# A change to a kernel

A Trainium2 kernel in Tile for eight cores. Each change is traced through the code before it is run; then its result is given, and at the end why.

## The inputs

From the reference program:

~~~python
kernel_name = 'mk_macaron_d1_jaxref_r8_867f2d'
_drawn_inputs = setup_float32
def setup_float32(seed: int=0):
    np.random.seed(seed)
    _w = jnp.asarray
    def _L0_attn_setup():
        import jax, jax.numpy as jnp
        import numpy as np
        B, L, D = (2, 256, 128)
        H, HD = (16, 64)
        LD = 32
        key = jax.random.key(0)
        ks = jax.random.split(key, 6)
        s = lambda fan_in: 1.0 / np.sqrt(fan_in)
        x_bld = jax.random.normal(ks[0], (B, L, D), dtype=jnp.float32)
        Wq = jax.random.normal(ks[1], (D, H, HD), dtype=jnp.float32) * s(D)
        Wkv_down = jax.random.normal(ks[2], (D, LD), dtype=jnp.float32) * s(D)
        Wk_up = jax.random.normal(ks[3], (LD, H, HD), dtype=jnp.float32) * s(LD)
        Wv_up = jax.random.normal(ks[4], (LD, H, HD), dtype=jnp.float32) * s(LD)
        Wout = jax.random.normal(ks[5], (H, HD, D), dtype=jnp.float32) * s(H * HD)
        return {'x_bld': x_bld, 'Wq': Wq, 'Wkv_down': Wkv_down, 'Wk_up': Wk_up, 'Wv_up': Wv_up, 'Wout': Wout}
    _L0_attn_in = _L0_attn_setup()
    def _L0_ffn_setup():
        import jax, jax.numpy as jnp
        import numpy as np
        INT4_QMAX = 7.0
        def simulate_quantize_int4(w):
            scale = jnp.max(jnp.abs(w)) / INT4_QMAX
            q = jnp.clip(jnp.round(w / scale), -8.0, 7.0)
            return q * scale
        key = jax.random.key(0)
        k_x, k_w, k_bias, k_a, k_b = jax.random.split(key, 5)
        d_in, features, rank = (128, 128, 16)
        x = jax.random.normal(k_x, (4, 1024, d_in), dtype=jnp.float32)
        kernel = jax.random.normal(k_w, (d_in, features), dtype=jnp.float32)
        bias = jax.random.normal(k_bias, (features,), dtype=jnp.float32)
        a = jax.random.normal(k_a, (d_in, rank), dtype=jnp.float32) * (1.0 / np.sqrt(d_in))
        b = jax.random.normal(k_b, (rank, features), dtype=jnp.float32) * 0.01
        return {'x': x, 'kernel': kernel, 'bias': bias, 'a': a, 'b': b}
    _L0_ffn_in = _L0_ffn_setup()
    _d = {'L0_attn_x_bld': _L0_attn_in['x_bld'], 'L0_attn_Wq': _L0_attn_in['Wq'], 'L0_attn_Wkv_down': _L0_attn_in['Wkv_down'], 'L0_attn_Wk_up': _L0_attn_in['Wk_up'], 'L0_attn_Wv_up': _L0_attn_in['Wv_up'], 'L0_attn_Wout': _L0_attn_in['Wout'], 'L0_ffn_kernel': _L0_ffn_in['kernel'], 'L0_ffn_bias': _L0_ffn_in['bias'], 'L0_ffn_a': _L0_ffn_in['a'], 'L0_ffn_b': _L0_ffn_in['b']}
    _x0 = _d['L0_attn_x_bld']
    _d['L0_attn_x_bld'] = jax.random.normal(jax.random.fold_in(jax.random.key(0), 1), (16, 512, 128), dtype=_x0.dtype)
    del _x0
    return _d
def setup_float32(seed=0):
    import zlib
    import numpy as np
    out = dict(_drawn_inputs(seed))
    spreads = {}
    factors = {'L0_ffn_a': 8.0, 'L0_ffn_b': 8.0}
    for name, (base, spread) in spreads.items():
        noise = np.random.default_rng([zlib.crc32(name.encode()), seed]).standard_normal(out[name].shape)
        drawn = base * np.exp(spread * noise) if base else spread * noise
        out[name] = jnp.asarray(drawn.astype(out[name].dtype))
    for name, factor in factors.items():
        out[name] = (out[name] * factor).astype(out[name].dtype)
    return out
def setup_inputs():
    return {k: jnp.asarray(v).astype(jnp.bfloat16) for k, v in setup_float32(0).items()}
~~~

## The kernel

This version passes the check below.

~~~python
import concourse.bass as bass
from concourse import mybir
from concourse.libnrt import PhysicalAddress, get_dma_mask_from_physical, logical_to_physical_core_id
BF = mybir.dt.bfloat16
F32 = mybir.dt.float32
ALU = mybir.AluOpType
ACTF = mybir.ActivationFunctionType
AX = mybir.AxisListType
NT = 8
MAGIC = 12582912.0
R7 = 0.14285714924335479736328125
def input_shard_spec():
    return {"L0_attn_x_bld": (("core_a", "core_b", "hbm"), None, None)}
def kernel(tc, ins, outs):
    nc = tc.nc
    out = outs[0]
    x = ins["L0_attn_x_bld"]
    Wq, Wkv = ins["L0_attn_Wq"], ins["L0_attn_Wkv_down"]
    Wk, Wv, Wo = ins["L0_attn_Wk_up"], ins["L0_attn_Wv_up"], ins["L0_attn_Wout"]
    kern, bias, la, lb = ins["L0_ffn_kernel"], ins["L0_ffn_bias"], ins["L0_ffn_a"], ins["L0_ffn_b"]
    V, S, G, PE = nc.vector, nc.scalar, nc.gpsimd, nc.tensor
    with tc.sbuf_pool(name="cst", bufs=1) as cst, \
         tc.sbuf_pool(name="wk", bufs=2) as wk, \
         tc.sbuf_pool(name="pp", bufs=6) as pp, \
         tc.psum_pool(name="ps", bufs=2) as ps, \
         tc.psum_pool(name="py", bufs=2) as py, \
         tc.psum_pool(name="pm", bufs=2) as pm:
        def m_tile(shape, dt, name):
            return pm.tile(shape, dt, name=name, tag="m")
        x_sb = cst.tile([128, NT, 128], BF, name="x_sb")
        xv = x.rearrange("b (t p) d -> p (b t) d", p=128)
        kern_sb = cst.tile([128, 128], BF, name="kern_sb")
        wq_sb = cst.tile([128, 8, 128], BF, name="wq_sb")
        wk_sb = cst.tile([32, 8, 128], BF, name="wk_sb")
        a_sb = cst.tile([128, 16], BF, name="a_sb")
        b_sb = cst.tile([16, 128], BF, name="b_sb")
        wkv_sb = cst.tile([128, 32], BF, name="wkv_sb")
        bias_bc = cst.tile([128, 128], BF, name="bias_bc")
        wv_sb = cst.tile([32, 8, 128], BF, name="wv_sb")
        wo_sb = cst.tile([128, 8, 128], BF, name="wo_sb")
        nc.sync.dma_start(out=kern_sb[:], in_=kern[:, :])
        S.dma_start(out=x_sb[:, 0:4, :], in_=xv[:, 0:4, :])
        nc.sync.dma_start(out=a_sb[:], in_=la[:, :])
        S.dma_start(out=wk_sb[:], in_=Wk.rearrange("c (p two) k -> c p (two k)", two=2))
        S.preload_act_table_set("natural_log_exp_and_others")
        nc.sync.dma_start(out=b_sb[:], in_=lb[:, :])
        nc.sync.dma_start(out=wq_sb[:], in_=Wq.rearrange("d (p two) k -> d p (two k)", two=2))
        nc.sync.dma_start(out=wkv_sb[:], in_=Wkv[:, :])
        nc.sync.dma_start(out=bias_bc[:], in_=bias.rearrange("(o f) -> o f", o=1).to_broadcast((128, 128)))
        nc.sync.dma_start(out=x_sb[:, 4:8, :], in_=xv[:, 4:8, :])
        nc.sync.dma_start(out=wv_sb[:], in_=Wv.rearrange("c (p two) k -> c p (two k)", two=2))
        nc.sync.dma_start(out=wo_sb[:], in_=Wo.rearrange("(p two) k o -> (two k) p o", two=2))
        ones = cst.tile([128, 128], BF, name="ones")
        ident = cst.tile([128, 128], BF, name="ident")
        cen = cst.tile([128, 128], BF, name="cen")
        wkT = cst.tile([128, 8, 2, 32], BF, name="wkT")
        wkvZ = cst.tile([128, 640], BF, name="wkvZ")
        eps = cst.tile([128, 1], F32, name="eps")
        mhalf = cst.tile([128, 4], F32, name="mhalf")
        v1 = cst.tile([128, NT, 33], BF, name="v1")
        wvT = cst.tile([128, 8, 128], BF, name="wvT")
        recv = cst.tile([128, 8, NT, 128], BF, name="recv")
        warm = cst.tile([128, 512], BF, name="warm")
        V.memset(warm[:], 0.0)
        V.memset(ones[:], 1.0)
        G.memset(cen[:], -1.0 / 128)
        G.affine_select(out=ident[:], in_=ones[:], pattern=[[-1, 128]], base=0, channel_multiplier=1,
                        compare_op=ALU.is_equal, fill=0.0)
        G.affine_select(out=cen[:], in_=cen[:], pattern=[[-1, 128]], base=0, channel_multiplier=1,
                        compare_op=ALU.not_equal, fill=127.0 / 128)
        V.memset(wkT[:], 0.0)
        V.memset(wkvZ[:], 0.0)
        V.memset(eps[:], 1e-5)
        V.memset(v1[:], 1.0)
        V.memset(mhalf[:], -0.5)
        G.memset(wvT[:], 0.0)
        G.memset(recv[:, :, 6:8, :], 0.0)
        x1 = cst.tile([128, NT, 128], BF, name="x1")
        xpb = cst.tile([128, NT, 128], F32, name="xpb")
        x1nT = cst.tile([128, NT, 128], BF, name="x1nT")
        xT = cst.tile([128, NT, 128], BF, name="xT")
        latZ = cst.tile([128, NT, 4, 128], BF, name="latZ")
        lat4 = cst.tile([128, 4, 128], BF, name="lat4")
        wkv4 = cst.tile([128, 4, 32], BF, name="wkv4")
        G.memset(latZ[:, 4:8, :, :], 0.0)
        qT = cst.tile([128, 2, 4, 512], BF, name="qT")
        r_all = cst.tile([128, NT, 16], F32, name="r_all")
        weff = cst.tile([128, 128], BF, name="weff")
        wc = cst.tile([128, 128], BF, name="wc")
        hb = cst.tile([128, 128], BF, name="hb")
        wqk = cst.tile([128, 4, 128], BF, name="wqk")
        wvo = cst.tile([128, 4, 128], BF, name="wvo")
        yn_all = cst.tile([128, NT, 4, 4, 32], BF, name="yn_all")
        osb = cst.tile([128, NT, 128], BF, name="osb")
        def small(n):
            return cst.tile([128, 1], F32, name=n)
        def warm_up(n, cols=512):
            for _ in range(n):
                pz = py.tile([128, 512], F32, name="pz", tag="y")
                PE.matmul(pz[:, 0:cols], warm[:, 0:128], warm[:, 0:cols], start=True, stop=True)
        def stats(src, n, mv):
            st = wk.tile([128, 4, 6], F32, name="st")
            for i in range(n):
                V.bn_stats(out=st[:, i, :], in_=src[:, i, :])
            for i in range(n):
                V.bn_aggr(out=mv[:, i, :], in_=st[:, i, :])
        def rstd(mv, n, on_act):
            ve = wk.tile([128, 4], F32, name="ve")
            rs = wk.tile([128, 4], F32, name="rs")
            if on_act:
                S.activation(ve[:, 0:n], mv[:, 0:n, 1], ACTF.Ln, bias=eps[:])
                S.activation(rs[:, 0:n], ve[:, 0:n], ACTF.Exp, scale=-0.5)
            else:
                G.tensor_scalar(out=ve[:, 0:n], in0=mv[:, 0:n, 1], scalar1=1e-5, scalar2=None, op0=ALU.add)
                G.tensor_tensor(out=rs[:, 0:n], in0=ve[:, 0:n], in1=mhalf[:, 0:n], op=ALU.pow)
            return rs
        def new_mv():
            return wk.tile([128, 4, 2], F32, name="mv")
        def norm(src, mv, rs, i, dst):
            V.tensor_scalar(out=dst, in0=src, scalar1=mv[:, i, 0:1], scalar2=rs[:, i:i + 1],
                            op0=ALU.subtract, op1=ALU.mult)
        def ffn_psum(t, w, xt):
            pf = m_tile([128, 128], F32, "pf")
            PE.matmul(pf[:], xt, w[:], start=True, stop=True)
            return pf
        def put_x1(t, pf, rs):
            V.scalar_tensor_tensor(out=x1[:, t, :], in0=pf[:], scalar=rs, in1=xpb[:, t, :], op0=ALU.mult, op1=ALU.add)
        def q_psum(t):
            pq = m_tile([128, 4, 128], F32, "pq")
            for g in range(4):
                PE.matmul(pq[:, g, :], wqk[:, g, :], x1nT[:, t, :], start=(g == 0), stop=(g == 3), skip_group_check=True)
            return pq
        def lat_psum(t):
            pl = m_tile([128, 4, 128], F32, "pl")
            for j in range(4):
                PE.matmul(pl[:, j, :], wkvZ[:, j * 128:j * 128 + 128], x1nT[:, t, :], start=(j == 0), stop=(j == 3),
                          skip_group_check=True)
            return pl
        def v_proj(t):
            pvv = m_tile([128, 32], F32, "pvv")
            PE.matmul(pvv[:], x1nT[:, t, :], wkv_sb[:], start=True, stop=True)
            V.tensor_copy(v1[:, t, 0:32], pvv[:])
        def q_cols(t):
            return qT[:, t // 4, :, (t % 4) * 128:(t % 4) * 128 + 128]
        def bias_add(t0, n):
            G.tensor_tensor(out=xpb[:, t0:t0 + n, :], in0=x_sb[:, t0:t0 + n, :],
                            in1=hb[:].unsqueeze(1).to_broadcast((128, n, 128)), op=ALU.add)
        def weights_vo():
            pv = m_tile([128, 8, 32], BF, "pv")
            for i in range(8):
                PE.transpose(pv[:, i, :], wv_sb[:, i, :], ident[0:32, 0:32])
            for par in range(2):
                for hh in range(2):
                    V.tensor_copy(
                        wvT[hh * 64:hh * 64 + 64, par::2, par * 64 + hh * 32:par * 64 + hh * 32 + 32],
                        pv[hh * 64:hh * 64 + 64, par::2, :])
            yield
            po = m_tile([128, 4, 128], F32, "po")
            for i in range(8):
                PE.matmul(po[:, i // 2, :], wvT[:, i, :], wo_sb[:, i, :], start=(i == 0), stop=(i == 7),
                          skip_group_check=True)
            V.tensor_copy(wvo[:], po[:])
            yield
        def front1(t0):
            ts = slice(t0, t0 + 2)
            c0 = (t0 - 4) * 128
            pf = m_tile([128, 2, 128], F32, "pf2")
            for i in range(2):
                PE.matmul(pf[:, i, :], xT[:, t0 + i, :], wc[:], start=(i == 0), stop=(i == 1), skip_group_check=True)
            for i in range(2):
                put_x1(t0 + i, pf[:, i, :], rs4[:, t0 - 4 + i:t0 - 3 + i])
            yield
            mv = new_mv()
            stats(x1[:, ts, :], 2, mv)
            rs = rstd(mv, 2, False)
            yield
            yield
            xn = wk.tile([128, 2, 128], BF, name="xn4")
            for i in range(2):
                norm(x1[:, t0 + i, :], mv, rs, i, xn[:, i, :])
            yield
            pt2 = m_tile([128, 2, 128], BF, "pt2")
            for i in range(2):
                PE.transpose(pt2[:, i, :], xn[:, i, :], ident[:])
            V.tensor_copy(x1nT[:, ts, :], pt2[:])
            yield
            xf = x1nT[:, ts, :].rearrange("p t c -> p (t c)")
            pl = m_tile([128, 2, 128], F32, "pl4")
            PE.matmul(pl[:], wkv4[:].rearrange("p r c -> p (r c)"), xf, start=True, stop=True)
            V.tensor_copy(lat4[:, t0 - 4:t0 - 2, :], pl[:])
            for j in range(4):
                nc.sync.dma_start(out=latZ[32 * j:32 * j + 32, ts, j, :], in_=lat4[32 * j:32 * j + 32, t0 - 4:t0 - 2, :])
            yield
            for g in range(0, 4, 2):
                pq = m_tile([128, 2, 256], F32, "pq4")
                for i in range(2):
                    PE.matmul(pq[:, i, :], wqk[:, g + i, :], xf, start=(i == 0), stop=(i == 1), skip_group_check=True)
                V.tensor_copy(qT[:, 1, g:g + 2, c0:c0 + 256], pq[:])
                yield
            pvv = m_tile([128, 2, 32], F32, "pvv4")
            for i in range(2):
                PE.matmul(pvv[:, i, :], x1nT[:, t0 + i, :], wkv_sb[:], start=(i == 0), stop=(i == 1), skip_group_check=True)
            V.tensor_copy(v1[:, ts, 0:32], pvv[:])
            yield
        def tail(t, yn, last):
            pt = m_tile([128, 4, 128], BF, "pty")
            for g in range(4):
                PE.transpose(pt[:, g, :], yn[:, g, :, :].rearrange("p a c -> p (a c)"), ident[:])
            ynT = wk.tile([128, 4, 128], BF, name="ynT")
            V.tensor_copy(ynT[:], pt[:])
            yield
            po = m_tile([128, 128], F32, "pox")
            for g in range(4):
                PE.matmul(po[:], ynT[:, g, :], wvo[:, g, :], start=(g == 0), stop=(g == 3))
            x2 = wk.tile([128, 1, 128], BF, name="x2")
            V.tensor_tensor(out=x2[:, 0, :], in0=po[:], in1=x1[:, t, :], op=ALU.add)
            mv = new_mv()
            stats(x2, 1, mv)
            rs = rstd(mv, 1, last)
            yield
            x2b = wk.tile([128, 128], F32, name="x2b")
            pt3 = m_tile([128, 128], BF, "pt3")
            PE.transpose(pt3[:], x2[:, 0, :], ident[:])
            xT3 = wk.tile([128, 128], BF, name="xT3")
            V.tensor_copy(xT3[:], pt3[:])
            (V if last else G).tensor_tensor(out=x2b[:], in0=x2[:, 0, :], in1=hb[:], op=ALU.add)
            yield
            pf = ffn_psum(t, wc, xT3[:])
            V.scalar_tensor_tensor(out=osb[:, t, :], in0=pf[:], scalar=rs[:, 0:1], in1=x2b[:], op0=ALU.mult, op1=ALU.add)
            yield
        chunks = []
        for t in range(NT):
            for jp in range(2):
                kbs = [t % 4] + list(range(t % 4))
                for i, kb in enumerate(kbs):
                    chunks.append((t // 4, t % 4, jp, kb, i == 0, i == len(kbs) - 1))
        state = {}
        def emit_S(c):
            b, qt, jp, kb, first, last = c
            s = ps.tile([128, 2, 4, 128], F32, name="s")
            for jj in range(2):
                PE.matmul(s[:, jj, :, :], latZ[:, b * 4 + kb, jp * 2 + jj, :],
                          qT[:, b, :, qt * 128:qt * 128 + 128], start=True, stop=True)
            p = pp.tile([128, 2, 4, 128], BF, name="p")
            S.activation(p[:], s[:], ACTF.Exp, scale=0.125)
            if kb == qt:
                G.affine_select(out=p[:], in_=p[:], pattern=[[0, 8], [1, 128]], base=0, channel_multiplier=-1,
                                compare_op=ALU.is_ge, fill=0.0)
            return p
        def emit_AV(c, p):
            b, qt, jp, kb, first, last = c
            t = b * 4 + qt
            if first:
                state["y", t, jp] = py.tile([128, 4, 2, 33], F32, name="y")
            y, yn = state["y", t, jp], yn_all[:, t, :, :, :]
            for g in range(4):
                for jj in range(2):
                    PE.matmul(y[:, g, jj, :], p[:, jj, g, :], v1[:, b * 4 + kb, :],
                              start=first and g == 0 and jj == 0, stop=last and g == 3 and jj == 1,
                              skip_group_check=True)
            if last:
                rr = r_all[:, t, jp * 8:jp * 8 + 8].rearrange("p (g j) -> p g j", g=4)
                V.reciprocal(rr, y[:, :, :, 32])
                V.tensor_tensor(out=yn[:, :, jp * 2:jp * 2 + 2, :], in0=y[:, :, :, 0:32],
                                in1=rr.unsqueeze(3).to_broadcast((128, 4, 2, 32)), op=ALU.mult)
                if jp == 1:
                    tails.append((t, tail(t, yn, t == NT - 1)))
        fronts, tails = [], []
        def step(q):
            while q:
                if next(q[0][1], 0) == 0:
                    t = q.pop(0)[0]
                    if q is tails:
                        finished(t)
                    continue
                return True
            return False
        ov = out.rearrange("(r b) (t p) d -> p r (b t) d", r=8, p=128)
        def broadcast(i, t0, n):
            inc = cc.remote_dma_broadcast_einops(recv[:, :, t0:t0 + n, :], osb[:, t0:t0 + n, :],
                                                 remote_sem=cc.sems[i], repeat="R p t c -> S p R t c")
            cc.wait_inc(cc.sems[i], inc, acquire=[recv[:, :, t0:t0 + n, :]])
            for t in range(t0, t0 + n):
                nc.sync.dma_start(out=ov[:, :, t, :], in_=recv[:, :, t, :])
        def finished(t):
            if t == 3:
                broadcast(0, 0, 4)
            if t == 5:
                broadcast(1, 4, 2)
        with tc.collective(replica_groups=[list(range(8))], shared_outs=[recv[:]], sems=4) as cc:
          with tc.manual_schedule(engines={mybir.EngineType.PE, mybir.EngineType.Activation, mybir.EngineType.DVE}):
            amax = cst.tile([128, 1], BF, name="amax")
            warm_up(4)
            warm_up(1, 256)
            V.tensor_reduce(out=amax[:], in_=kern_sb[:], axis=AX.X, op=ALU.max, apply_absolute_value=True)
            pa = m_tile([1, 128], BF, "pa")
            PE.transpose(pa[:], amax[:], ident[:])
            gmax = cst.tile([1, 1], BF, name="gmax")
            V.tensor_reduce(out=gmax[:], in_=pa[:], axis=AX.X, op=ALU.max)
            warm_up(1)
            pg = m_tile([128, 1], F32, "pg")
            PE.matmul(pg[:], ones[0:1, :], gmax[:], start=True, stop=True)
            pat = m_tile([16, 128], BF, "pat")
            PE.transpose(pat[:], a_sb[:], ident[:])
            aT = cst.tile([16, 128], BF, name="aT")
            S.mul(aT[:], pat[:], 0.5)
            pk = ps.tile([128, 8, 32], BF, name="pk", tag="s")
            for i in range(8):
                PE.transpose(pk[:, i, :], wk_sb[:, i, :], ident[0:32, 0:32])
            S.copy(wkT[0:64, :, 0, :], pk[0:64, :, :])
            S.copy(wkT[64:128, :, 1, :], pk[64:128, :, :])
            ptx = m_tile([128, 3, 128], BF, "ptx3")
            for i in range(1, 4):
                PE.transpose(ptx[:, i - 1, :], x_sb[:, i, :], ident[:])
            warm_up(2, 256)
            rg, gm, s0, e0, e1, scale = small("rg"), small("gm"), small("s0"), small("e0"), small("e1"), small("scale")
            rinv, d0, d1, nd, hs = small("rinv"), small("d0"), small("d1"), small("nd"), small("hs")
            q0 = cst.tile([128, 128], F32, name="q0")
            q1 = cst.tile([128, 128], F32, name="q1")
            V.tensor_copy(gm[:], pg[:])
            V.reciprocal(rg[:], pg[:])
            V.tensor_scalar(out=s0[:], in0=gm[:], scalar1=R7, scalar2=None, op0=ALU.mult)
            V.tensor_scalar(out=rinv[:], in0=rg[:], scalar1=7.0, scalar2=None, op0=ALU.mult)
            V.scalar_tensor_tensor(out=e0[:], in0=s0[:], scalar=-8.0, in1=gm[:], op0=ALU.mult, op1=ALU.add)
            V.tensor_scalar(out=q0[:], in0=kern_sb[:], scalar1=rinv[:], scalar2=384.0, op0=ALU.mult, op1=ALU.add)
            V.tensor_tensor(out=e1[:], in0=e0[:], in1=s0[:], op=ALU.add)
            mv0 = new_mv()
            stats(x_sb[:, 0:1, :], 1, mv0)
            rs0 = rstd(mv0, 1, True)
            S.mul(hb[:], bias_bc[:], 0.5)
            xn0 = cst.tile([128, 128], BF, name="xn0")
            G.tensor_scalar(out=xn0[:], in0=x_sb[:, 0, :], scalar1=mv0[:, 0, 0:1], scalar2=rs0[:, 0:1],
                            op0=ALU.subtract, op1=ALU.mult)
            bias_add(0, 1)
            bias_add(1, 3)
            S.copy(xT[:, 1:4, :], ptx[:])
            wqT = cst.tile([128, 8, 128], BF, name="wqT")
            for half in range(2):
                pt = ps.tile([128, 4, 128], BF, name="ptq", tag="s")
                for i in range(4):
                    PE.transpose(pt[:, i, :], wq_sb[:, half * 4 + i, :], ident[:])
                S.copy(wqT[:, half * 4:half * 4 + 4, :], pt[:])
            V.scalar_tensor_tensor(out=scale[:], in0=e1[:], scalar=R7, in1=s0[:], op0=ALU.mult, op1=ALU.add)
            V.tensor_scalar(out=q0[:], in0=q0[:], scalar1=-384.0, scalar2=None, op0=ALU.add)
            V.scalar_tensor_tensor(out=d0[:], in0=scale[:], scalar=-8.0, in1=gm[:], op0=ALU.mult, op1=ALU.add)
            V.tensor_scalar(out=hs[:], in0=scale[:], scalar1=0.5, scalar2=None, op0=ALU.mult)
            V.tensor_tensor(out=d1[:], in0=d0[:], in1=scale[:], op=ALU.add)
            V.tensor_tensor(out=nd[:], in0=d1[:], in1=rg[:], op=ALU.mult)
            V.scalar_tensor_tensor(out=q1[:], in0=q0[:], scalar=nd[:], in1=q0[:], op0=ALU.mult, op1=ALU.add)
            warm_up(1, 256)
            pt0 = m_tile([128, 128], BF, "pt0")
            PE.transpose(pt0[:], xn0[:], ident[:])
            S.copy(xT[:, 0, :], pt0[:])
            pab = m_tile([128, 128], F32, "pab")
            PE.matmul(pab[:], aT[:], b_sb[:], start=True, stop=True)
            V.tensor_scalar(out=q1[:], in0=q1[:], scalar1=MAGIC, scalar2=-MAGIC, op0=ALU.add, op1=ALU.add)
            V.tensor_scalar(out=q1[:], in0=q1[:], scalar1=-8.0, scalar2=7.0, op0=ALU.max, op1=ALU.min)
            pw = ps.tile([128, 8, 64], F32, name="pw", tag="s")
            for i in range(8):
                PE.matmul(pw[:, i, :], wqT[:, i, :], wkT[:, i, :, :], start=(i == 0), stop=(i == 7), skip_group_check=True)
            S.copy(wqk[:], pw[:].rearrange("p (g i) c -> p g (i c)", g=4))
            V.scalar_tensor_tensor(out=weff[:], in0=q1[:], scalar=hs[:], in1=pab[:], op0=ALU.mult, op1=ALU.add)
            warm_up(2, 128)
            pf0 = ffn_psum(0, weff, xT[:, 0, :])
            pc = m_tile([128, 128], F32, "pc")
            PE.matmul(pc[:], cen[:], weff[:], start=True, stop=True)
            warm_up(3, 256)
            S.copy(wc[:], pc[:])
            mv1 = new_mv()
            st1 = wk.tile([128, 4, 6], F32, name="st")
            V.bn_stats(out=st1[:, 0, :], in_=x_sb[:, 1, :])
            V.bn_stats(out=st1[:, 1, :], in_=x_sb[:, 2, :])
            V.tensor_tensor(out=x1[:, 0, :], in0=pf0[:], in1=xpb[:, 0, :], op=ALU.add)
            V.bn_stats(out=st1[:, 2, :], in_=x_sb[:, 3, :])
            mva = new_mv()
            st2 = wk.tile([128, 4, 6], F32, name="st")
            V.bn_stats(out=st2[:, 0, :], in_=x1[:, 0, :])
            V.bn_aggr(out=mv1[:, 0, :], in_=st1[:, 0, :])
            V.bn_aggr(out=mva[:, 0, :], in_=st2[:, 0, :])
            V.bn_aggr(out=mv1[:, 1, :], in_=st1[:, 1, :])
            V.bn_aggr(out=mv1[:, 2, :], in_=st1[:, 2, :])
            mv4 = cst.tile([128, 4, 2], F32, name="mv4")
            st4 = cst.tile([128, 4, 6], F32, name="st4")
            rsa = rstd(mva, 1, True)
            rs1 = rstd(mv1, 3, True)
            pf = py.tile([128, 3, 128], F32, name="pf123", tag="y")
            for i in range(3):
                PE.matmul(pf[:, i, :], xT[:, 1 + i, :], wc[:], start=(i == 0), stop=(i == 2), skip_group_check=True)
            ptx4 = ps.tile([128, 4, 128], BF, name="ptx4", tag="s")
            for i in range(4):
                PE.transpose(ptx4[:, i, :], x_sb[:, 4 + i, :], ident[:])
            warm_up(3, 256)
            V.tensor_copy(wkvZ[:].rearrange("p (r z) -> p r z", z=160)[:, :, 0:32],
                          wkv_sb[:].unsqueeze(1).to_broadcast((128, 4, 32)))
            xn2 = cst.tile([128, 4, 128], BF, name="xn2")
            norm(x1[:, 0, :], mva, rsa, 0, xn2[:, 0, :])
            put_x1(1, pf[:, 0, :], rs1[:, 0:1])
            mvb = new_mv()
            stats(x1[:, 1:2, :], 1, mvb)
            pt2 = m_tile([128, 128], BF, "pt2")
            PE.transpose(pt2[:], xn2[:, 0, :], ident[:])
            warm_up(2, 256)
            S.copy(x1nT[:, 0, :], pt2[:])
            put_x1(2, pf[:, 1, :], rs1[:, 1:2])
            pqs = [m_tile([128, 2, 128], F32, "pqs") for _ in range(2)]
            for g in range(4):
                PE.matmul(pqs[g // 2][:, g % 2, :], wqk[:, g, :], x1nT[:, 0, :],
                          start=(g % 2 == 0), stop=(g % 2 == 1), skip_group_check=True)
            pls = [ps.tile([128, 2, 128], F32, name="pls", tag="s") for _ in range(2)]
            for j in range(4):
                PE.matmul(pls[j // 2][:, j % 2, :], wkvZ[:, j * 128:j * 128 + 128], x1nT[:, 0, :],
                          start=(j % 2 == 0), stop=(j % 2 == 1), skip_group_check=True)
            warm_up(3, 256)
            S.copy(q_cols(0)[:, 0:2, :], pqs[0][:])
            V.tensor_copy(q_cols(0)[:, 2:4, :], pqs[1][:])
            S.copy(latZ[:, 0, 0:2, :], pls[0][:])
            V.tensor_copy(latZ[:, 0, 2:4, :], pls[1][:])
            rsb = rstd(mvb, 1, True)
            norm(x1[:, 1, :], mvb, rsb, 0, xn2[:, 1, :])
            p_0 = emit_S(chunks[0])
            pt2 = py.tile([128, 128], BF, name="pt2b", tag="y")
            PE.transpose(pt2[:], xn2[:, 1, :], ident[:])
            V.tensor_copy(x1nT[:, 1, :], pt2[:])
            put_x1(3, pf[:, 2, :], rs1[:, 2:3])
            mvc = new_mv()
            stats(x1[:, 2:4, :], 2, mvc)
            rsc = rstd(mvc, 2, False)
            pq = m_tile([128, 4, 128], F32, "pq")
            for g in range(4):
                PE.matmul(pq[:, g, :], wqk[:, g, :], x1nT[:, 1, :], start=(g == 0), stop=(g == 3), skip_group_check=True)
            V.tensor_copy(q_cols(1), pq[:])
            pls = [py.tile([128, 2, 128], F32, name="plb", tag="y") for _ in range(2)]
            for j in range(4):
                PE.matmul(pls[j // 2][:, j % 2, :], wkvZ[:, j * 128:j * 128 + 128], x1nT[:, 1, :],
                          start=(j % 2 == 0), stop=(j % 2 == 1), skip_group_check=True)
            for k in range(2):
                V.tensor_copy(latZ[:, 1, 2 * k:2 * k + 2, :], pls[k][:])
            p_1 = emit_S(chunks[1])
            v_proj(0)
            v_proj(1)
            V.tensor_copy(xT[:, 4:8, :], ptx4[:])
            V.tensor_copy(wkv4[:], wkv_sb[:].unsqueeze(1).to_broadcast((128, 4, 32)))
            ve4 = cst.tile([128, 4], F32, name="ve4")
            rs4 = cst.tile([128, 4], F32, name="rs4")
            def raw1():
                for h in range(2):
                    for i in range(2 * h, 2 * h + 2):
                        V.bn_stats(out=st4[:, i, :], in_=x_sb[:, 4 + i, :])
                    yield
                for i in range(4):
                    V.bn_aggr(out=mv4[:, i, :], in_=st4[:, i, :])
                G.tensor_scalar(out=ve4[:], in0=mv4[:, :, 1], scalar1=1e-5, scalar2=None, op0=ALU.add)
                G.tensor_tensor(out=rs4[:], in0=ve4[:], in1=mhalf[:], op=ALU.pow)
                yield
            def front0(t):
                norm(x1[:, t, :], mvc, rsc, t - 2, xn2[:, t, :])
                if t == 2:
                    yield
                pt2 = m_tile([128, 128], BF, "pt2")
                PE.transpose(pt2[:], xn2[:, t, :], ident[:])
                V.tensor_copy(x1nT[:, t, :], pt2[:])
                yield
                V.tensor_copy(q_cols(t), q_psum(t)[:])
                yield
                V.tensor_copy(latZ[:, t, :, :], lat_psum(t)[:])
                v_proj(t)
                yield
            bias_add(4, 4)
            fronts += [(2, front0(2)), (-1, raw1()), (3, front0(3)), (-1, weights_vo()), (5, front1(4)), (7, front1(6))]
            def need(t):
                while any(tt == t or tt == t + 1 and t % 2 == 0 and t >= 4 for tt, _ in fronts):
                    step(fronts)
            pend = [(chunks[0], p_0), (chunks[1], p_1)]
            LAG = 3
            for i, c in enumerate(chunks):
                if i < 2:
                    continue
                need(c[0] * 4 + c[1])
                p = emit_S(c)
                pend.append((c, p))
                step(fronts)
                if 8 <= i < 18 and i % 2 == 0:
                    step(fronts)
                if i >= 18:
                    step(tails)
                if i >= 20 and len(tails) > 1:
                    step(tails)
                if len(pend) > LAG:
                    emit_AV(*pend.pop(0))
            while pend:
                emit_AV(*pend.pop(0))
                step(tails)
            while tails:
                step(tails)
          for arm in tc.SwitchCoreId([mybir.EngineType.Pool], n=128):
                rank = arm.logical % 8
                root = logical_to_physical_core_id(arm.logical - rank, trn_type="TRN2")
                me = arm.pa.phys
                for i, t in enumerate((6, 7)):
                    if rank:
                        pa = PhysicalAddress.from_phys(root)
                        cc.remote_dma(recv[:, rank, t, :], osb[:, t, :], remote_sem=cc.sems[2 + i], pid=pa.pnc,
                                      routing_id=pa.rid, dma_engine_mask=get_dma_mask_from_physical(me, root))
                    else:
                        total = sum(bin(get_dma_mask_from_physical(
                            logical_to_physical_core_id(arm.logical + r, trn_type="TRN2"), me)).count("1")
                            for r in range(1, 8))
                        cc.wait_inc(cc.sems[2 + i], total, acquire=[recv[:, 1:8, t, :]])
          for t in (6, 7):
                nc.sync.dma_start(out=ov[:, 0, t, :], in_=osb[:, t, :])
          for t in (6, 7):
                nc.sync.dma_start(out=ov[:, 1:8, t, :], in_=recv[:, 1:8, t, :])
~~~

## The check

Each version is built for the chip and then run in the instruction-level simulator with its race detector on. The run must end, and the outputs must be finite and agree with the reference within bounds. A version can fail by a data race, a semaphore race, a deadlock, NaN or inf, wrong values, a read of memory that it has not written, or a refusal by the build. The simulator fills memory that was never written with NaN and refuses most reads of bytes that still belong to an earlier tile. Tile gives a tile its slot at its first write; tiles of one tag take their slots in the order in which the code first writes them, while other ready work may be reordered; a deadlock over slots is found when the kernel is built.

## Change 1, to the kernel above

~~~diff
--- before.py
+++ after.py
@@ -20,7 +20,7 @@
     kern, bias, la, lb = ins["L0_ffn_kernel"], ins["L0_ffn_bias"], ins["L0_ffn_a"], ins["L0_ffn_b"]
     V, S, G, PE = nc.vector, nc.scalar, nc.gpsimd, nc.tensor
     with tc.sbuf_pool(name="cst", bufs=1) as cst, \
-         tc.sbuf_pool(name="wk", bufs=2) as wk, \
+         tc.sbuf_pool(name="wk", bufs=5) as wk, \
          tc.sbuf_pool(name="pp", bufs=6) as pp, \
          tc.psum_pool(name="ps", bufs=2) as ps, \
          tc.psum_pool(name="py", bufs=2) as py, \
@@ -146,6 +146,7 @@
             G.tensor_tensor(out=xpb[:, t0:t0 + n, :], in0=x_sb[:, t0:t0 + n, :],
                             in1=hb[:].unsqueeze(1).to_broadcast((128, n, 128)), op=ALU.add)
         def weights_vo():
+            yield 1, 0.55
             pv = m_tile([128, 8, 32], BF, "pv")
             for i in range(8):
                 PE.transpose(pv[:, i, :], wv_sb[:, i, :], ident[0:32, 0:32])
@@ -154,14 +155,14 @@
                     V.tensor_copy(
                         wvT[hh * 64:hh * 64 + 64, par::2, par * 64 + hh * 32:par * 64 + hh * 32 + 32],
                         pv[hh * 64:hh * 64 + 64, par::2, :])
-            yield
+            yield 2, 0.6
             po = m_tile([128, 4, 128], F32, "po")
             for i in range(8):
                 PE.matmul(po[:, i // 2, :], wvT[:, i, :], wo_sb[:, i, :], start=(i == 0), stop=(i == 7),
                           skip_group_check=True)
             V.tensor_copy(wvo[:], po[:])
-            yield
         def front1(t0):
+            yield 1, 0.55
             ts = slice(t0, t0 + 2)
             c0 = (t0 - 4) * 128
             pf = m_tile([128, 2, 128], F32, "pf2")
@@ -169,46 +170,45 @@
                 PE.matmul(pf[:, i, :], xT[:, t0 + i, :], wc[:], start=(i == 0), stop=(i == 1), skip_group_check=True)
             for i in range(2):
                 put_x1(t0 + i, pf[:, i, :], rs4[:, t0 - 4 + i:t0 - 3 + i])
-            yield
+            yield 1, 0.6
             mv = new_mv()
             stats(x1[:, ts, :], 2, mv)
             rs = rstd(mv, 2, False)
-            yield
-            yield
+            yield 3, 0.45
             xn = wk.tile([128, 2, 128], BF, name="xn4")
             for i in range(2):
                 norm(x1[:, t0 + i, :], mv, rs, i, xn[:, i, :])
-            yield
+            yield 2, 0.2
             pt2 = m_tile([128, 2, 128], BF, "pt2")
             for i in range(2):
                 PE.transpose(pt2[:, i, :], xn[:, i, :], ident[:])
             V.tensor_copy(x1nT[:, ts, :], pt2[:])
-            yield
+            yield 1, 0.33
             xf = x1nT[:, ts, :].rearrange("p t c -> p (t c)")
             pl = m_tile([128, 2, 128], F32, "pl4")
             PE.matmul(pl[:], wkv4[:].rearrange("p r c -> p (r c)"), xf, start=True, stop=True)
             V.tensor_copy(lat4[:, t0 - 4:t0 - 2, :], pl[:])
             for j in range(4):
                 nc.sync.dma_start(out=latZ[32 * j:32 * j + 32, ts, j, :], in_=lat4[32 * j:32 * j + 32, t0 - 4:t0 - 2, :])
-            yield
             for g in range(0, 4, 2):
+                yield 1, 0.6
                 pq = m_tile([128, 2, 256], F32, "pq4")
                 for i in range(2):
                     PE.matmul(pq[:, i, :], wqk[:, g + i, :], xf, start=(i == 0), stop=(i == 1), skip_group_check=True)
                 V.tensor_copy(qT[:, 1, g:g + 2, c0:c0 + 256], pq[:])
-                yield
+            yield 1, 0.13
             pvv = m_tile([128, 2, 32], F32, "pvv4")
             for i in range(2):
                 PE.matmul(pvv[:, i, :], x1nT[:, t0 + i, :], wkv_sb[:], start=(i == 0), stop=(i == 1), skip_group_check=True)
             V.tensor_copy(v1[:, ts, 0:32], pvv[:])
-            yield
         def tail(t, yn, last):
+            yield 2, 0.33
             pt = m_tile([128, 4, 128], BF, "pty")
             for g in range(4):
                 PE.transpose(pt[:, g, :], yn[:, g, :, :].rearrange("p a c -> p (a c)"), ident[:])
             ynT = wk.tile([128, 4, 128], BF, name="ynT")
             V.tensor_copy(ynT[:], pt[:])
-            yield
+            yield 2, 0.5
             po = m_tile([128, 128], F32, "pox")
             for g in range(4):
                 PE.matmul(po[:], ynT[:, g, :], wvo[:, g, :], start=(g == 0), stop=(g == 3))
@@ -217,17 +217,20 @@
             mv = new_mv()
             stats(x2, 1, mv)
             rs = rstd(mv, 1, last)
-            yield
             x2b = wk.tile([128, 128], F32, name="x2b")
+            if not last:
+                G.tensor_tensor(out=x2b[:], in0=x2[:, 0, :], in1=hb[:], op=ALU.add)
+            yield 1, 0.13
             pt3 = m_tile([128, 128], BF, "pt3")
             PE.transpose(pt3[:], x2[:, 0, :], ident[:])
             xT3 = wk.tile([128, 128], BF, name="xT3")
             V.tensor_copy(xT3[:], pt3[:])
-            (V if last else G).tensor_tensor(out=x2b[:], in0=x2[:, 0, :], in1=hb[:], op=ALU.add)
-            yield
+            if last:
+                V.tensor_tensor(out=x2b[:], in0=x2[:, 0, :], in1=hb[:], op=ALU.add)
+            yield 2, 0.27
             pf = ffn_psum(t, wc, xT3[:])
             V.scalar_tensor_tensor(out=osb[:, t, :], in0=pf[:], scalar=rs[:, 0:1], in1=x2b[:], op0=ALU.mult, op1=ALU.add)
-            yield
+            finished(t)
         chunks = []
         for t in range(NT):
             for jp in range(2):
@@ -264,17 +267,34 @@
                 V.tensor_tensor(out=yn[:, :, jp * 2:jp * 2 + 2, :], in0=y[:, :, :, 0:32],
                                 in1=rr.unsqueeze(3).to_broadcast((128, 4, 2, 32)), op=ALU.mult)
                 if jp == 1:
-                    tails.append((t, tail(t, yn, t == NT - 1)))
-        fronts, tails = [], []
-        def step(q):
-            while q:
-                if next(q[0][1], 0) == 0:
-                    t = q.pop(0)[0]
-                    if q is tails:
-                        finished(t)
-                    continue
-                return True
-            return False
+                    prev = state.get("tails", [])
+                    state["tails"] = prev + [Task(tail(t, yn, t == NT - 1), None,
+                                                  lambda: wvo_task.done and all(k.done for k in prev[:-1]))]
+                    tasks.append(state["tails"][-1])
+        tasks = []
+        clock = [0]
+        class Task:
+            def __init__(self, gen, tile, after=None):
+                self.gen, self.tile, self.after, self.done = gen, tile, after, False
+                gap, self.cost = next(gen)
+                self.ready = clock[0] + gap - 1
+            def run(self):
+                nxt = next(self.gen, None)
+                if nxt is None:
+                    self.done = True
+                    tasks.remove(self)
+                else:
+                    self.ready, self.cost = clock[0] + nxt[0], nxt[1]
+        def run_tasks(budget):
+            for t in list(tasks):
+                if t.ready <= clock[0] and t.cost <= budget + 0.05 and (t.after is None or t.after()):
+                    budget -= t.cost
+                    t.run()
+        def need(t):
+            for k in list(tasks):
+                if k.tile is not None and k.tile <= t:
+                    while not k.done:
+                        k.run()
         ov = out.rearrange("(r b) (t p) d -> p r (b t) d", r=8, p=128)
         def broadcast(i, t0, n):
             inc = cc.remote_dma_broadcast_einops(recv[:, :, t0:t0 + n, :], osb[:, t0:t0 + n, :],
@@ -444,54 +464,58 @@
             rs4 = cst.tile([128, 4], F32, name="rs4")
             def raw1():
                 for h in range(2):
+                    yield 1, 0.4
                     for i in range(2 * h, 2 * h + 2):
                         V.bn_stats(out=st4[:, i, :], in_=x_sb[:, 4 + i, :])
-                    yield
+                yield 1, 0.3
                 for i in range(4):
                     V.bn_aggr(out=mv4[:, i, :], in_=st4[:, i, :])
                 G.tensor_scalar(out=ve4[:], in0=mv4[:, :, 1], scalar1=1e-5, scalar2=None, op0=ALU.add)
                 G.tensor_tensor(out=rs4[:], in0=ve4[:], in1=mhalf[:], op=ALU.pow)
-                yield
+                yield 3, 0.0
             def front0(t):
+                yield 1, 0.22
                 norm(x1[:, t, :], mvc, rsc, t - 2, xn2[:, t, :])
-                if t == 2:
-                    yield
+                yield 1, 0.13
                 pt2 = m_tile([128, 128], BF, "pt2")
                 PE.transpose(pt2[:], xn2[:, t, :], ident[:])
                 V.tensor_copy(x1nT[:, t, :], pt2[:])
-                yield
+                yield 1, 0.6
                 V.tensor_copy(q_cols(t), q_psum(t)[:])
-                yield
+                yield 1, 0.6
                 V.tensor_copy(latZ[:, t, :, :], lat_psum(t)[:])
+                yield 1, 0.1
                 v_proj(t)
-                yield
             bias_add(4, 4)
-            fronts += [(2, front0(2)), (-1, raw1()), (3, front0(3)), (-1, weights_vo()), (5, front1(4)), (7, front1(6))]
-            def need(t):
-                while any(tt == t or tt == t + 1 and t % 2 == 0 and t >= 4 for tt, _ in fronts):
-                    step(fronts)
+            clock[0] = 2
+            raw_task = Task(raw1(), None)
+            f3 = Task(front0(3), 3)
+            f4 = Task(front1(4), 4, lambda: raw_task.done)
+            f6 = Task(front1(6), 6, lambda: f4.cost <= 0.33 or f4.done)
+            wvo_task = Task(weights_vo(), None, lambda: f4.done)
+            tasks[:0] = [Task(front0(2), 2), raw_task, f3, f4, wvo_task, f6]
             pend = [(chunks[0], p_0), (chunks[1], p_1)]
             LAG = 3
             for i, c in enumerate(chunks):
                 if i < 2:
                     continue
+                clock[0] = i
                 need(c[0] * 4 + c[1])
                 p = emit_S(c)
                 pend.append((c, p))
-                step(fronts)
-                if 8 <= i < 18 and i % 2 == 0:
-                    step(fronts)
-                if i >= 18:
-                    step(tails)
-                if i >= 20 and len(tails) > 1:
-                    step(tails)
+                budget = 0.85
                 if len(pend) > LAG:
+                    if pend[0][0][5]:
+                        budget -= 0.45
                     emit_AV(*pend.pop(0))
+                run_tasks(budget)
             while pend:
+                clock[0] += 1
                 emit_AV(*pend.pop(0))
-                step(tails)
-            while tails:
-                step(tails)
+                run_tasks(1.0)
+            while tasks:
+                clock[0] += 1
+                run_tasks(1.0)
           for arm in tc.SwitchCoreId([mybir.EngineType.Pool], n=128):
                 rank = arm.logical % 8
                 root = logical_to_physical_core_id(arm.logical - rank, trn_type="TRN2")
~~~

### Trace

1. The hunks in order.
- `wk` goes from 2 to 5 buffers (tags `st`, `ve`, `rs`, `mv`, `xn4`, `ynT`, `x2`, `x2b`, `xT3`).
- `weights_vo`, `front1`: bare `yield`s become `yield gap, cost`, with one before the first work and none after the last; PSUM tag `m`.
- `tail`: the same, plus the `x2b` add on GpSimd moves ahead of the `pt3` transpose (on Vector for the last tile), and `finished(t)` is called at the end.
- `emit_AV`, `step`: replaced by `Task`, `run_tasks`, `need`, and a `tasks` list.
- `raw1`, `front0`: yields with costs.
- Main loop: a budget, AV before tasks, two drain loops.

2. Python names. `Task.__init__` runs `next(gen)`, so every generator must yield a pair before its work: `yield 1, 0.55`, `yield 2, 0.33`, `yield 1, 0.4`, `yield 1, 0.22` all do. `tail` calls `finished`, defined later but before any tail runs. `wvo_task` is read inside a lambda called by `run_tasks`, after its assignment. `prev + [...]` builds a new list, so each lambda keeps its own `prev`. `run_tasks` walks `list(tasks)`, so `tasks.remove(self)` is harmless. All names resolve.

3. Does `need` force a task before its inputs exist? It ignores `after`, so the schedule has to be run. The chunks are 0-1 (t=0), 2-5, 6-11, 12-19, 20-21, 22-25, 26-31, 32-39. At trip i, AV takes chunk i-3, from i=3; a `last` chunk leaves 0.40 of 0.85.
- i=2: front0(2) 0.22, raw1 0.4, f3 0.22 run.
- i=3 (0.40): front0(2) 0.13 and f3 0.13 run; raw1 0.4 > 0.32.
- i=4: raw1's second `bn_stats` half runs; tail 0 is created.
- i=5 (0.85): front0(2) 0.6, then raw1 0.3 against 0.25+0.05; raw1's `rs4` pow is emitted, with ready 8.
- i=6: `need(2)` finishes front0(2): `latZ` tile 2, then `v_proj(2)`.
- i=7: f3 q. i=8: raw1 done. i=9: f3 latZ. i=10: f3 `v_proj` done, and f4 begins (0.55 of 0.75).
So `mv4` and `rs4` are written before f4's `put_x1`, and tile 3 is complete before `need(3)` at i=12. Even if the float comparison at i=5 went the other way, raw1 would get a chance at i=6 with 0.40, well before i=20.

4. Middle trips.
- i=12: f4 stats, ready 15. i=15: f4 norm. f4.cost is now 0.2, so f6 is unlocked, but 0.55 > 0.45.
- i=16: f6 first step. i=17: f4 transpose, f6 stats (0.6 against 0.65+0.05).
- i=18: f4 lat and DMAs. i=19: f4's first q pair.
- i=20: `need(4)` runs f4 to its end; wvo's first step follows.
- i=21: f6 norm. i=23, 24: f6 transpose, lat.
- i=25: wvo 0.6 runs and is done.
- i=26: `need(6)` finishes f6; tail 0 starts.
First readers: S of chunk 20 reads `latZ` and `qT` of tile 4 after `need(4)`; AV of chunk 20, at i=23, reads `v1` of tile 4. S of chunk 26 follows f6. Each write precedes its read in program order, so Tile tracks the dependence, including the `latZ` DMAs from `lat4`.

5. Do f4 and f6 clash when interleaved? They write `x1`, `x1nT`, `lat4`, `qT`, `v1` at disjoint tile indices. Every `m` tile is filled by TensorE and emptied by Vector inside one step; none lives across a yield. With two `m` slots, the next matmul waits only for a Vector read issued earlier. No slot cycle.

6. Tails wait for `wvo_task.done`, so `wvo` is written before `wvo[:, g, :]` is read. Their inputs sit in `yn_all`, `x1` and `osb`, all indexed by t in a one-buffer pool, so a delay of 20 trips overwrites nothing.
- i=26: tail 0 step 1. i=27: tail 1 step 1; tail 2 is held by `prev[:-1]`, tail 0 not done.
- i=28: 0.5 > 0.45, nothing. i=29: tail 0 step 2. i=30: tail 0 step 3 (0.13), tail 1 step 2 (0.5 of 0.72).
- i=31: tail 1 step 3. i=32: tail 0 done, and tail 2 starts in the same pass. i=33: tail 1 done, tail 3 starts.
At most two tails are live.

7. Can five `wk` slots deadlock the in-order engines? `rs` and `mv` live across yields: f4 holds one from i=12 to 15, f6 from 17 to 21, and each tail holds one `rs` for two or three steps. f4 and f6 are past their `norm` before the first tail allocates at i=29. So at most two or three are live, under five. `ynT`, `x2`, `x2b` and `xT3` are live at most two deep. Closed.

8. Can tail 3 finish before tail 2, so that `broadcast(0, 0, 4)` sends an unwritten `osb` tile? Both tails pass the same cost list. The earlier tail stands first in the list, reaches each stage no later, and so has a ready time no later and sees at least as much budget. A cost the earlier tail cannot pay at a given stage, the later one cannot pay at that stage either. Hence no overtaking: `osb` 0 to 3 are written before `finished(3)`, and 4, 5 before `finished(5)`. The last tail writes tile 7, read by the later remote DMA after `while tasks` has drained.

9. Does the drain end? The last loop grants 1.0 per tick against a largest tail cost of 0.5, and tails unlock in order. The AVs of chunks 37 to 39 run in `while pend`, creating tail 7 at chunk 39. It ends.

10. The moved `x2b` add: GpSimd reads `x2` and `hb`, both SBUF bf16, and writes SBUF fp32; the Trainium skill's PSUM page bars GpSimd from PSUM only. Its reader `scalar_tensor_tensor` comes two yields later. For `last`, Vector writes it before the final step. Both cases are covered.

11. Pool's blocking wait. `cc.wait_inc` for broadcast 0 follows this core's own send and depends on the other cores' tail 3, which depends on nothing after this core's wait. All cores run the same order, so no cross-core cycle; semaphores and increments are unchanged. The sync-queue `latZ` DMAs of f6 are emitted by i=26; S of chunks 26 to 31 reads that `latZ`, TensorE runs tail 3 after those in the order written, and the output DMAs depend on tail 3 through the broadcast, so the `latZ` DMAs do not sit behind the wait on `recv`.

12. Space: a `wk` set is about 2.7 KB, so three more add about 8 KB per partition; `recv` 16 KB, `latZ`, `qT`, `yn_all` 8 KB each and `pp` 12 KB leave the total far below the 208 KiB that the Trainium skill's SBUF page gives as usable. PSUM pools are unchanged.

13. Weighing. No fault was found. The riskiest access is `broadcast(0, 0, 4)` reading all four `osb` tiles with two tails in flight; it closes with `for t in list(tasks)` in order and the `prev[:-1]` condition. Next is f4 forced by `need(4)` past its `after`, closed by raw1 done at i=8. The forecast is a pass.

Verdict before the run: it passes the check (chance of passing: 90 in 100).

### Result

The version passed the check.

## Why change 1 passed

A near version deadlocked:

~~~text
concourse.bass_interp.DeadlockException: Deadlock detected!
Tile ynT_992 (needed by I-993, InstTensorCopy from kernel.py::210) is waiting for a slot of tag 'ynT' (without tag= or offset=, a tile's tag is its name) of pool 'wk' (bufs=2); all of that tag's slots are held by ynT_964, ynT_985.
Tile pox_1031 (needed by I-1032, InstMatmult from kernel.py::214) is waiting for a slot of tag 'm' of pool 'pm' (bufs=2); all of that tag's slots are held by pty_1009, pty_987.
If the tiles on a line above must be live at the same time, raise bufs= for their tag or give some of them another tag.
[cut]
~~~

From that version to this one:

~~~diff
--- before.py
+++ after.py
@@ -21,5 +21,5 @@
     V, S, G, PE = nc.vector, nc.scalar, nc.gpsimd, nc.tensor
     with tc.sbuf_pool(name="cst", bufs=1) as cst, \
-         tc.sbuf_pool(name="wk", bufs=2) as wk, \
+         tc.sbuf_pool(name="wk", bufs=5) as wk, \
          tc.sbuf_pool(name="pp", bufs=6) as pp, \
          tc.psum_pool(name="ps", bufs=2) as ps, \
@@ -268,5 +268,8 @@
                                 in1=rr.unsqueeze(3).to_broadcast((128, 4, 2, 32)), op=ALU.mult)
                 if jp == 1:
-                    tasks.append(Task(tail(t, yn, t == NT - 1), None, lambda: wvo_task.done))
+                    prev = state.get("tails", [])
+                    state["tails"] = prev + [Task(tail(t, yn, t == NT - 1), None,
+                                                  lambda: wvo_task.done and all(k.done for k in prev[:-1]))]
+                    tasks.append(state["tails"][-1])
         tasks = []
         clock = [0]
~~~

The easiest place to break was the tails' shared slots. Tails queue up until `wvo_task.done` (i=25). `ynT` is written in a tail's first step and read by the `pox` matmuls in its second, which costs 0.5.

The near version gated only on `wvo_task.done`. Replaying its budgets by hand, tail 0 takes its first step at i=26, tails 1 and 2 at i=27, tail 3 at i=28, and the first `pox` comes only at i=29. That makes four `ynT` tiles in code order before any release; with `bufs=2` the third already has no slot. The message agrees: `ynT_992` waits on `ynT_964` and `ynT_985`, while `pox_1031` waits for an `m` slot held by `pty_1009` and `pty_987`. Likely `pty_987` feeds the blocked copy and `pty_1009` is the next tail's, emptied by a Vector copy behind it. So the Vector copy waits for a `pox` read, and `pox` waits for Vector copies.

Here `all(k.done for k in prev[:-1])` lets tail n start only when every tail up to n-2 is done. Two tails are live at most, so two `ynT` tiles, and `wk` now has five slots. No run of either edit alone is shown. The deciding rule is the message's: a tag's live tiles must not outnumber its slots when the release lies behind the waiter.

On a chip. No chip run of this version is shown, and a pass in the simulator leaves that open.

The trace in hindsight. The forecast was right. Step 6 decided it, with step 7: tail 2 "is held by `prev[:-1]`", so `ynT` is at most two deep. A recount of the budgets confirms the trips in steps 3, 4 and 6.

Step 11 is false in "Pool's blocking wait": `cc.wait_inc` here declares a count and itself holds no engine; later accesses of `acquire=[recv[:, :, t0:t0 + n, :]]` wait. Step 6 is off in "a delay of 20 trips": tail 0 is created at i=4 and starts at i=26, 22 trips. Step 6 also counts `osb` among the tails' inputs, but a tail only writes it. None of these changes the outcome.

The result settles the doubts about slot cycles, tail order before `broadcast`, and termination for this schedule in the simulator.

To carry over. When a budgeted scheduler interleaves generators whose tiles live across a yield, count how many can pass the allocating step before the first reaches the releasing step, and compare it with the tag's `bufs`, tracing the in-order engines for a cycle.
